# A change to a kernel

A Trainium2 kernel in raw Bass. Each change is traced through the code before it is run; then its result is given, and at the end why.

## The inputs

From the reference program:

~~~python
kernel_name = 'mk_cond_resid_d1_seqx_r2_0a40cd'
_drawn_inputs = setup_inputs
def setup_inputs(seed: int=0):
    np.random.seed(seed)
    _w = jnp.asarray
    def _rec_inputs():
        import jax
        import jax.numpy as jnp
        _rk = jax.random.key(seed)
        x = -0.000125 + 0.9999 * jax.random.normal(jax.random.fold_in(_rk, 1), (8, 512, 512), jnp.float32)
        _lenS = 512 - jax.random.randint(jax.random.fold_in(_rk, 7), (8,), 0, max(1, 512 // 4) + 1, jnp.int32)
        _lenS2 = 512 - jax.random.randint(jax.random.fold_in(_rk, 8), (8,), 0, max(1, 512 // 4) + 1, jnp.int32)
        cond_1024 = -0.00493535 + 1.00056 * jax.random.normal(jax.random.fold_in(_rk, 11), (8, 512), jnp.float32)
        return (x, cond_1024)
    x, cond_1024 = _rec_inputs()
    def _L0_cond_setup():
        import jax, jax.numpy as jnp
        import numpy as np
        INPUT_DIM = 512
        LATENT_DIM = 512
        key = jax.random.key(seed)
        ks = jax.random.split(key, 8)
        B, T = (64, 256)
        concat_dim = INPUT_DIM + LATENT_DIM
        s = lambda fan_in: 1.0 / np.sqrt(fan_in)
        return {'x': jax.random.normal(ks[0], (B, T, INPUT_DIM), dtype=jnp.float32), 'h0': jax.random.normal(ks[1], (B, LATENT_DIM), dtype=jnp.float32), 'w_W': jax.random.uniform(ks[2], (concat_dim, 2 * LATENT_DIM), jnp.float32, -s(concat_dim), s(concat_dim)), 'w_b': jax.random.uniform(ks[3], (2 * LATENT_DIM,), jnp.float32, -s(concat_dim), s(concat_dim)), 'wx_W': jax.random.uniform(ks[4], (INPUT_DIM, LATENT_DIM), jnp.float32, -s(INPUT_DIM), s(INPUT_DIM)), 'wx_b': jax.random.uniform(ks[5], (LATENT_DIM,), jnp.float32, -s(INPUT_DIM), s(INPUT_DIM)), 'wh_W': jax.random.uniform(ks[6], (LATENT_DIM, LATENT_DIM), jnp.float32, -s(LATENT_DIM), s(LATENT_DIM)), 'wh_b': jax.random.uniform(ks[7], (LATENT_DIM,), jnp.float32, -s(LATENT_DIM), s(LATENT_DIM))}
    _L0_cond_all = _L0_cond_setup()
    _L0_cond_in = {k: v for k, v in _L0_cond_all.items() if k in ('w_W', 'w_b', 'wx_W', 'wx_b', 'wh_W', 'wh_b')}
    del _L0_cond_all
    return {'x': x, 'cond_1024': cond_1024, 'L0_cond_w_W': _L0_cond_in['w_W'], 'L0_cond_w_b': _L0_cond_in['w_b'], 'L0_cond_wx_W': _L0_cond_in['wx_W'], 'L0_cond_wx_b': _L0_cond_in['wx_b'], 'L0_cond_wh_W': _L0_cond_in['wh_W'], 'L0_cond_wh_b': _L0_cond_in['wh_b']}
def setup_inputs(seed=0):
    import zlib
    import numpy as np
    out = dict(_drawn_inputs(seed))
    spreads = {}
    factors = {'L0_cond_w_b': 25.789, 'L0_cond_wx_b': 2.765, 'L0_cond_wh_b': 5.617}
    for name, (base, spread) in spreads.items():
        noise = np.random.default_rng([zlib.crc32(name.encode()), seed]).standard_normal(out[name].shape)
        drawn = base * np.exp(spread * noise) if base else spread * noise
        out[name] = jnp.asarray(drawn.astype(out[name].dtype))
    for name, factor in factors.items():
        out[name] = (out[name] * factor).astype(out[name].dtype)
    return out
~~~

## The kernel

This version passes the check below. Lines that stand in the diff are not repeated here, as marked.

~~~python
import concourse.bass as bass
# ... lines 2 to 152 stand in the diff
        @block.tensor
        def _(pe):
            def x_products(plan, i_next, unit0):
                for u, k in plan:
# ... lines 157 to 210 stand in the diff
            for s in range(STEPS):
                step(STEPS * (BLOCKS - 1), s)
# ... lines 213 to 236 stand in the diff
                act.activation(n_twice, m_pre[:, o, :, 1].unsqueeze(2).to_broadcast([P, HB, 2]), ACT.Tanh)\
# ... lines 238 to 279 stand in the diff
                other = bass.ds(act.snap((i + 1) % 2), 1)
                unit0 = act.snap(i * UNITS + UNITS)
                for s in range(STEPS):
                    step(t0, s, this, other, unit0, False)
            final = slice((BLOCKS - 1) % 2, (BLOCKS - 1) % 2 + 1)
            for s in range(STEPS):
# ... lines 286 to 378 stand in the diff
                    step(t0, i, s)
            for s in range(STEPS):
# ... lines 381 to 431 stand in the diff
    from concourse.bass_utils import run_bass_kernel_spmd
    x, cond = np.asarray(x), np.asarray(cond_1024)
    w_W, wx_W, wh_W = np.asarray(L0_cond_w_W), np.asarray(L0_cond_wx_W), np.asarray(L0_cond_wh_W)
    w_b, wx_b, wh_b = np.asarray(L0_cond_w_b), np.asarray(L0_cond_wx_b), np.asarray(L0_cond_wh_b)
    B, T, D = x.shape
    KC = D // P
    J = P // Q
    def by_partition(a, axis):
        a = np.moveaxis(a, axis, 0)
        a = a.reshape(J, KC, Q, *a.shape[1:]).swapaxes(1, 2)
        return a.reshape(P, KC, *a.shape[3:])
    def gates(rz, m):
# ... lines 444 to 459 stand in the diff
    args = {n: nc.dram_tensor(f"in_{n}", a.shape, F32, kind="ExternalInput").ap() for n, a in arrays.items()}
    out = nc.dram_tensor("out_h", (P, KC, T, B), F32, kind="ExternalOutput").ap()
    build(nc, out=out, **args)
    r = run_bass_kernel_spmd(nc, [{f"in_{n}": a for n, a in arrays.items()}], core_ids=[0])
    got = r.results[0]["out_h"]
    got = got.reshape(J, Q, KC, T, B).transpose(4, 3, 0, 2, 1)
    return np.ascontiguousarray(got.reshape(B, T, D))
~~~

## The check

Each version is built for the chip and then run in the instruction-level simulator with its race detector on. The run must end, and the outputs must be finite and agree with the reference within bounds. A version can fail by a data race, a semaphore race, a deadlock, NaN or inf, wrong values, a read of memory that it has not written, or a refusal by the build. The simulator fills memory that was never written with NaN and refuses most reads of bytes that still belong to an earlier tile. The race detector takes semaphore waits and drains, with what follows from them, as order. Queue order serves between TensorE's matmuls and transposes, except in the row-tile case below; on another engine it does not order a compute instruction's write after an earlier compute instruction's read, whatever the distance. It also counts as data races, when nothing orders them, two engines on one PSUM bank and 32-partition quadrant, reads included; two matmuls from different row tiles of one tiling mode into one bank and quadrant; and two Pool instructions in which different Q7 cores both read or both write the same 16 partitions, the cores being counted from each operand's start partition. A wait on an engine's compute instruction covers its earlier compute instructions. Most reads of SBUF or PSUM bytes last written under another tensor's name are refused, padding included.

## Change 1, to the kernel above

~~~diff
--- before.py
+++ after.py
@@ -2,151 +2,128 @@
 from concourse import mybir
 from contextlib import ExitStack
 F32 = mybir.dt.float32
-BF16 = mybir.dt.bfloat16
 ALU = mybir.AluOpType
 ACT = mybir.ActivationFunctionType
-AX = mybir.AxisListType
 P = 128
 Q = 32
 def build(nc, x, h0, w_h, w_x, b_x, b_h, out):
     KC, T, B = x.shape[1], x.shape[2], x.shape[3]
-    D = KC * P
     GATES = 3
     R, M, Z = range(GATES)
-    N = GATES * D
-    PARTS = 3
     HALVES = 2
     HC = KC // HALVES
     HB = HC * B
     STEPS = 16
     BLOCKS = T // STEPS
     TOK = STEPS * B
-    UNITS = GATES * KC
+    UNITS = HALVES * GATES * HC
     Y_HALF = STEPS // 2
     S = STEPS - 1
     TILES = P // Q
-    RM = 2 * P
+    COLS = GATES * P
     x_list = [(u, k) for u in range(UNITS) for k in range(KC)]
-    X_PER_STEP = len(x_list) // STEPS
-    X_PLAN = [x_list[X_PER_STEP * s:X_PER_STEP * (s + 1)] for s in range(STEPS)]
+    X_FROM = [-(-len(x_list) * s // (STEPS - 1)) for s in range(STEPS)] + [len(x_list)]
+    X_PLAN = [x_list[X_FROM[s]:X_FROM[s + 1]] for s in range(STEPS)]
     X_ENDS = [[u for u, k in plan if k == KC - 1] for plan in X_PLAN]
-    PITCH = B + Q
-    SLOTS = PARTS + 1
+    RM_A = (0, P, 0)
+    RMZ_B = (P, P + P // 2, 1)
+    Z_A = (2 * P + P // 2, P // 2, 2)
+    GROUP_BANKS = 3
+    WX_PARTS = 6
+    PAIR = 2
     TRI = 3
     REGION = HB * TRI
-    HALF = PARTS * REGION + 2
+    HALF = REGION + 2
     ctx = ExitStack()
     with ctx:
-        def sb(name, shape, dt):
+        def sb(name, shape, dt=F32):
             return ctx.enter_context(nc.sbuf_tensor(name, shape, dt))
         def sem(name):
             return ctx.enter_context(nc.semaphore(name))
         def halves(name):
             return [sem(f"{name}{o}") for o in range(HALVES)]
-        x_sb = sb("x_sb", [P, KC, T * B], F32)
-        wx = sb("wx", [P, KC, UNITS, P], F32)
-        wh_rest = sb("wh_rest", [P, KC, N], F32)
-        wh = sb("wh", [P, PARTS, KC, N], BF16)
-        bias_x = sb("bias_x", [P, UNITS], F32)
-        bias_h = sb("bias_h", [P, KC], F32)
-        xg = sb("xg", [P, 2, STEPS, GATES, KC, B], F32)
-        h_0 = sb("h_0", [P, KC, B], F32)
-        h = sb("h", [P, STEPS, HALVES, HALF], F32)
-        y = sb("y", [P, KC, STEPS, B], F32)
-        pre_r = sb("pre_r", [P, KC, B], F32)
-        pre_z = sb("pre_z", [P, HALVES, HC, B], F32)
-        m_by = sb("m_by", [P, HALVES, HB, 2], F32)
-        m_add = sb("m_add", [P, HALVES, HB, 2], F32)
-        m_pre = sb("m_pre", [P, HALVES, HB, 2], F32)
-        h_by = sb("h_by", [P, HALVES, HB, TRI], F32)
-        warm = sb("warm", [P, KC], F32)
+        x_sb = sb("x_sb", [P, KC, T * B])
+        wx = sb("wx", [P, UNITS, KC, P])
+        wh = sb("wh", [P, KC, TILES, COLS])
+        bias_x = sb("bias_x", [P, UNITS])
+        bias_h = sb("bias_h", [P, KC])
+        xg = sb("xg", [P, 2, STEPS, UNITS, B])
+        h_0 = sb("h_0", [P, KC, B])
+        h = sb("h", [P, STEPS, HALVES, HALF])
+        y = sb("y", [P, KC, STEPS, B])
+        turned = sb("turned", [P, HALVES, GATES, HC, Q])
+        add = sb("add", [P, 2, HALVES, GATES, HB, PAIR])
+        pre_r = sb("pre_r", [P, HALVES, HB])
+        pre_z = sb("pre_z", [P, HALVES, HB])
+        m_by = sb("m_by", [P, HALVES, HB, PAIR])
+        m_pre = sb("m_pre", [P, HALVES, HB, PAIR])
+        h_by = sb("h_by", [P, HALVES, HB, TRI])
+        warm = sb("warm", [P, KC])
         ps = ctx.enter_context(nc.psum_tensor("ps", [P, 8, 512], F32))
-        RM_BANK, R_TERMS, M_TERMS, Z_BANK, X_BANK = 0, 1, 2, 3, 5
-        def terms(g):
-            return ps[:, R_TERMS + g, 0:KC * PITCH].rearrange("p (c w) -> p c w", w=PITCH)
-        def mid(part, s, o):
-            at = 1 + part * REGION
-            return h[:, s, o, at:at + REGION].rearrange("p (i w) -> p i w", w=TRI)[:, :, 1]
-        h_bf = h[:, :, :, :].bitcast(BF16)
-        def mid_top(part, s, o):
-            at = 2 * (1 + part * REGION)
-            return h_bf[:, s, o, at:at + 2 * REGION].rearrange("p (i w) -> p i w", w=2 * TRI)[:, :, 3]
-        def parts_of(s, k):
+        X_BANK = 4
+        def h_of(s, k):
             o, ci = divmod(k, HC)
-            at = 2 * (1 + TRI * ci + 1) + 1
-            step = 2 * TRI * HC
-            return h_bf[:, s, o, at:at + step * (PARTS * B - 1) + 1:step]
-        def by_chunk(a, slot):
-            return a[:, :, :, slot].rearrange("p o (b c) -> p o c b", c=HC)
-        def z_slots(o):
-            return ps[:, Z_BANK + o, 0:HC * SLOTS * B].rearrange("p (c s b) -> p c s b", c=HC, s=SLOTS)
+            at = 1 + TRI * B * ci + 1
+            return h[:, s, o, at:at + TRI * (B - 1) + 1:TRI]
+        def product_of(o, g):
+            return turned[:, o, g, :, 0:B]
+        def x_of(par, o, g):
+            return add[:, par, o, g, :, 1].rearrange("p (c b) -> p c b", b=B)
         bias_loaded = sem("bias_loaded")
         h0_loaded = sem("h0_loaded")
-        wh_loaded = [sem(f"wh_loaded{k}") for k in range(KC)]
-        wx_loaded = sem("wx_loaded")
+        wh_loaded = sem("wh_loaded")
+        wx_loaded = [sem(f"wx_loaded{i}") for i in range(WX_PARTS)]
+        x0_loaded = sem("x0_loaded")
         x_loaded = sem("x_loaded")
         y_stored = sem("y_stored")
-        first_cut = [sem(f"first_cut{k}") for k in range(KC)]
-        next_cut = [sem(f"next_cut{k}") for k in range(KC)]
-        rest_left = [sem(f"rest_left{k}") for k in range(KC)]
         start_h = sem("start_h")
         ps_cleared = sem("ps_cleared")
         constants = sem("constants")
-        rm_done = sem("rm_done")
-        z_done = halves("z_done")
+        rm_a_done = sem("rm_a_done")
+        z_a_done = sem("z_a_done")
+        rmz_b_done = sem("rmz_b_done")
+        rm_a_turned = sem("rm_a_turned")
+        z_a_turned = sem("z_a_turned")
+        rmz_b_turned = sem("rmz_b_turned")
         x_product = sem("x_product")
-        r_turned = sem("r_turned")
-        m_turned = sem("m_turned")
-        r_summed = sem("r_summed")
-        hm_summed = sem("hm_summed")
+        r_summed = halves("r_summed")
         z_summed = halves("z_summed")
-        r_ready = sem("r_ready")
+        r_ready = halves("r_ready")
         z_ready = halves("z_ready")
         m_pre_ready = halves("m_pre_ready")
         tanh_ready = halves("tanh_ready")
-        h_written = halves("h_written")
-        rest1_written = halves("rest1_written")
         h_ready = halves("h_ready")
-        xr_placed = sem("xr_placed")
-        xz_placed = sem("xz_placed")
-        xm_placed = sem("xm_placed")
-        bh_placed = sem("bh_placed")
+        x_placed = sem("x_placed")
+        hm_ready = halves("hm_ready")
         xg_ready = sem("xg_ready")
         xg_turned = sem("xg_turned")
-        y_early = sem("y_early")
-        y_late = sem("y_late")
+        y_added = sem("y_added")
         block = ctx.enter_context(nc.Block())
         def held(eng, value):
             return value if isinstance(value, int) else eng.snap(value)
         @block.sync
         def _(sp):
             sp.sem_inc(y_stored, 16)
-            sp.dma_start(h_0[:, :, :], h0).then_inc(h0_loaded, 16)
-            sp.dma_start(bias_x[:, :], b_x).then_inc(bias_loaded, 16)
-            sp.dma_start(bias_h[:, :], b_h).then_inc(bias_loaded, 16)
             x_flat = x.rearrange("p c t b -> p c (t b)")
             out_flat = out.rearrange("p c t b -> p c (t b)")
-            def load_wh(k):
-                sp.dma_start(wh_rest[:, k, :], w_h[:, k, :]).then_inc(wh_loaded[k], 16)
-            for i in range(2):
-                sp.dma_start(x_sb[:, :, i * TOK:(i + 1) * TOK], x_flat[:, :, i * TOK:(i + 1) * TOK])\
-                    .then_inc(x_loaded, 16)
-            for k in range(KC // 2):
-                load_wh(k)
+            sp.dma_start(x_sb[:, :, 0:TOK], x_flat[:, :, 0:TOK]).then_inc(x0_loaded, 16)
+            for i in range(WX_PARTS):
+                us = slice(i * UNITS // WX_PARTS, (i + 1) * UNITS // WX_PARTS)
+                sp.dma_start(wx[:, us], w_x[:, us]).then_inc(wx_loaded[i], 16)
+                if i == 0:
+                    sp.dma_start(bias_x[:, :], b_x).then_inc(bias_loaded, 16)
+                    sp.dma_start(bias_h[:, :], b_h).then_inc(bias_loaded, 16)
+                    sp.dma_start(h_0[:, :, :], h0).then_inc(h0_loaded, 16)
             for k in range(KC):
-                sp.dma_start(wx[:, k, :, :], w_x[:, k, :, :]).then_inc(wx_loaded, 16)
-            for k in range(KC // 2, KC):
-                load_wh(k)
+                sp.dma_start(wh[:, k], w_h[:, k]).then_inc(wh_loaded, 16)
+            sp.dma_start(x_sb[:, :, TOK:2 * TOK], x_flat[:, :, TOK:2 * TOK]).then_inc(x_loaded, 16)
             with sp.Fori(2, BLOCKS) as i:
-                sp.wait_ge(x_loaded, sp.snap(i * 16))
+                sp.wait_ge(x_loaded, sp.snap(i * 16 - 16))
                 cols = bass.ds(sp.snap(i * TOK), TOK)
                 sp.dma_start(x_sb[:, :, cols], x_flat[:, :, cols]).then_inc(x_loaded, 16)
-            sp.wait_ge(x_loaded, BLOCKS * 16)
-            sp.sem_inc(x_loaded, 16)
+            sp.wait_ge(x_loaded, (BLOCKS - 1) * 16)
             with sp.Fori(0, BLOCKS) as i:
-                done = sp.snap(i + 2)
-                sp.wait_ge(y_early, done)
-                sp.wait_ge(y_late, done)
+                sp.wait_ge(y_added, sp.snap(i * STEPS + 2 * STEPS))
                 sp.dma_start(out_flat[:, :, bass.ds(sp.snap(i * TOK), TOK)],
                              y[:, :, :, :].rearrange("p c t b -> p c (t b)")).then_inc(y_stored, 16)
             sp.wait_ge(y_stored, 16 * (BLOCKS + 1))
@@ -157,54 +134,39 @@
                     if k == 0 and not (isinstance(unit0, int) and unit0 + u < 2):
                         pe.wait_ge(xg_ready, unit0 + (u - 1))
                     cols = slice(0, TOK) if isinstance(i_next, int) else bass.ds(i_next * TOK, TOK)
-                    mm = pe.matmul(ps[:, X_BANK + u % 2, 0:TOK], wx[:, k, u, :], x_sb[:, k, cols],
+                    if isinstance(i_next, int) and k == 0 and u * WX_PARTS % UNITS == 0:
+                        pe.wait_ge(wx_loaded[u * WX_PARTS // UNITS], 16)
+                    mm = pe.matmul(ps[:, X_BANK + u % 2, 0:TOK], wx[:, u, k, :], x_sb[:, k, cols],
                                    start=(k == 0), stop=(k == KC - 1))
                     if k == KC - 1:
                         mm.then_inc(x_product, 1)
-            def rm_products(ks, s):
-                for k in ks:
-                    for part in range(PARTS):
-                        for j in range(TILES):
-                            mm = pe.matmul(ps[Q * j:Q * j + PARTS * B, RM_BANK, 0:RM],
-                                           parts_of(s - 1 if s else S, k),
-                                           wh[:, part, k, j * RM:(j + 1) * RM],
-                                           start=(k == 0 and part == 0),
-                                           stop=(k == KC - 1 and part == PARTS - 1),
-                                           tile_position=(0, Q * j))
-                return mm
-            def z_products(o, s):
-                for ci in range(HC):
-                    col = 2 * D + (HC * o + ci) * P
-                    for k in range(KC):
-                        for part in range(PARTS):
-                            mm = pe.matmul(ps[:, Z_BANK + o, ci * SLOTS * B:(ci * SLOTS + PARTS) * B],
-                                           wh[:, part, k, col:col + P], parts_of(s - 1 if s else S, k),
-                                           start=(ci == 0 and k == 0 and part == 0),
-                                           stop=(ci == HC - 1 and k == KC - 1 and part == PARTS - 1),
-                                           skip_group_check=True)
+            def products(group, half, s):
+                at, cols, bank = group
+                for k in range(half * HC, (half + 1) * HC):
+                    for j in range(TILES):
+                        mm = pe.matmul(ps[Q * j:Q * j + B, bank, 0:cols], h_of(s - 1 if s else S, k),
+                                       wh[:, k, j, at:at + cols], start=(k == 0), stop=(k == KC - 1),
+                                       tile_position=(0, Q * j))
                 return mm
             def step(t0, s):
                 nxt = held(pe, t0 + (s + 1))
-                pe.wait_ge(m_turned, nxt)
                 pe.wait_ge(h_ready[0], nxt)
-                rm_products(range(HC), s)
+                products(RM_A, 0, s)
+                products(RMZ_B, 0, s)
                 pe.wait_ge(h_ready[1], nxt)
-                rm_products(range(HC, KC), s).then_inc(rm_done, 1)
-                pe.wait_ge(xz_placed, nxt)
-                for o in range(HALVES):
-                    z_products(o, s).then_inc(z_done[o], 1)
-            pe.wait_ge(x_loaded, 2 * 16)
-            pe.wait_ge(wx_loaded, KC * 16)
+                products(RM_A, 1, s).then_inc(rm_a_done, 1)
+                products(Z_A, 0, s)
+                products(Z_A, 1, s).then_inc(z_a_done, 1)
+                products(RMZ_B, 1, s).then_inc(rmz_b_done, 1)
+            pe.wait_ge(x0_loaded, 16)
             x_products(x_list, 0, 0)
-            for k in range(KC):
-                pe.wait_ge(first_cut[k], 1)
-                pe.wait_ge(next_cut[k], PARTS - 1)
+            pe.wait_ge(wh_loaded, KC * 16)
             pe.wait_ge(ps_cleared, 1)
             with nc.Fori(0, BLOCKS - 1, engines=(mybir.EngineType.PE,), hint_back_edge=True) as i:
                 t0 = pe.snap(i * STEPS)
                 nxt_block = pe.snap(i + 1)
                 unit0 = pe.snap(i * UNITS + UNITS)
-                pe.wait_ge(x_loaded, pe.snap(t0 + 3 * 16))
+                pe.wait_ge(x_loaded, pe.snap(i * 16 + 16))
                 for s in range(STEPS):
                     step(t0, s)
                     x_products(X_PLAN[s], nxt_block, unit0)
@@ -213,24 +175,20 @@
         @block.scalar
         def _(act):
             def empty(u, which, unit0):
-                g, c = divmod(u, KC)
                 act.wait_ge(bias_loaded, 2 * 16)
                 act.wait_ge(x_product, unit0 + (u + 1))
-                dst = xg[:, which, :, g, c, :].rearrange("p a t b -> p (a t) b")
+                dst = xg[:, which, :, u, :].rearrange("p a t b -> p (a t) b")
                 act.activation(dst, ps[:, X_BANK + u % 2, 0:TOK].rearrange("p (t b) -> p t b", b=B),
                                ACT.Identity, bias=bias_x[:, u:u + 1]).then_inc(xg_ready, 1)
-            def place_xr(which, s):
-                act.activation(terms(R)[:, :, 0:B], xg[:, which, s, R].rearrange("p a c b -> p (a c) b"), ACT.Copy)\
-                    .then_inc(xr_placed, 1)
-            def place_xz(which, s):
-                dst = ps[:, Z_BANK:Z_BANK + HALVES, 0:HC * SLOTS * B] \
-                    .rearrange("p o (c s b) -> p o c s b", c=HC, s=SLOTS)[:, :, :, PARTS, :]
-                src = xg[:, which, s, Z].rearrange("p a (o c) b -> p (a o) c b", c=HC)
-                act.activation(dst, src, ACT.Copy).then_inc(xz_placed, 1)
+            def place_x(which, s):
+                dst = add[:, s % 2].rearrange("p o g i w -> p (o g i) w")[:, :, 1]
+                act.activation(dst, xg[:, which, s].rearrange("p a u b -> p (a u b)"), ACT.Copy).then_inc(x_placed, 1)
+            def reset(o, nxt):
+                act.wait_ge(r_summed[o], nxt)
+                act.activation(m_by[:, o, :, 1], pre_r[:, o, :], ACT.Sigmoid).then_inc(r_ready[o], 1)
             def update(o, nxt):
                 act.wait_ge(z_summed[o], nxt)
-                act.activation(h_by[:, o, :, 2].rearrange("p (b c) -> p c b", c=HC), pre_z[:, o, :, :], ACT.Sigmoid)\
-                    .then_inc(z_ready[o], 1)
+                act.activation(h_by[:, o, :, 2], pre_z[:, o, :], ACT.Sigmoid).then_inc(z_ready[o], 1)
             def new(o, s, nxt):
                 act.wait_ge(m_pre_ready[o], nxt)
                 n_twice = h[:, s - 1 if s else S, o, 1:1 + REGION].rearrange("p (i w) -> p i w", w=TRI)[:, :, 0::2]
@@ -238,42 +196,27 @@
                     .then_inc(tanh_ready[o], 1)
             def step(t0, s, this, other, unit0, last):
                 nxt = held(act, t0 + (s + 1))
-                act.wait_ge(r_summed, nxt)
-                act.activation(by_chunk(m_by, 1), pre_r[:, :, :].rearrange("p (o c) b -> p o c b", c=HC), ACT.Sigmoid)\
-                    .then_inc(r_ready, 1)
+                reset(0, nxt)
                 update(0, nxt)
                 new(0, s, nxt)
+                reset(1, nxt)
                 update(1, nxt)
                 new(1, s, nxt)
                 if not last:
                     for u in X_ENDS[s]:
                         empty(u, other, unit0)
                 if s < S:
-                    place_xr(this, s + 1)
-                    place_xz(this, s + 1)
+                    place_x(this, s + 1)
                 elif not last:
                     act.wait_ge(xg_ready, unit0 + UNITS)
                     act.sem_inc(xg_turned, 1)
-                    place_xr(other, 0)
-                    place_xz(other, 0)
+                    place_x(other, 0)
             act.wait_ge(bias_loaded, 2 * 16)
             act.activation(warm[:, :], bias_h[:, :], ACT.Sigmoid)
-            act.wait_ge(ps_cleared, 1)
-            bh = bias_h[:, :].unsqueeze(2).to_broadcast([P, KC, B])
-            act.activation(terms(M)[:, :, 0:B], bh, ACT.Copy).then_inc(bh_placed, 1)
-            def cut_part(part, k):
-                act.wait_ge(rest_left[k], part)
-                act.activation(wh[:, part, k, :], wh_rest[:, k, :], ACT.Copy).then_inc(next_cut[k], 1)
-            for part, k in ((1, 0), (1, 1), (2, 0), (2, 1)):
-                cut_part(part, k)
-            cuts = {5: [(1, 2)], 8: [(1, 3), (2, 2)], 10: [(2, 3)]}
             for u in range(UNITS):
                 empty(u, slice(0, 1), 0)
-                for part, k in cuts.get(u, []):
-                    cut_part(part, k)
             act.wait_ge(xg_ready, UNITS)
-            place_xr(slice(0, 1), 0)
-            place_xz(slice(0, 1), 0)
+            place_x(slice(0, 1), 0)
             with nc.Fori(0, BLOCKS - 1, engines=(mybir.EngineType.Activation,), hint_back_edge=True) as i:
                 t0 = act.snap(i * STEPS)
                 this = bass.ds(act.snap(i % 2), 1)
@@ -286,93 +229,67 @@
                 step(STEPS * (BLOCKS - 1), s, final, None, None, True)
         @block.vector
         def _(dve):
-            def turn(g, done):
-                dve.transpose(terms(g)[:, :, B:B + Q],
-                              ps[:, RM_BANK, g * P:(g + 1) * P].rearrange("p (c q) -> p c q", q=Q)).then_inc(done, 1)
-            def summed(g):
-                return terms(g)[:, :, 0:(1 + PARTS) * B].rearrange("p c (s b) -> p c b s", b=B)
-            def sum_z(o, nxt):
-                dve.wait_ge(z_done[o], nxt)
-                dve.tensor_reduce(pre_z[:, o, :, :], z_slots(o).rearrange("p c s b -> p c b s"), AX.X, ALU.add)\
-                    .then_inc(z_summed[o], 1)
-            def mix_m(o):
+            def turn(bank, o, g0, g1):
+                cols = (g1 - g0) * HC * Q
+                return dve.transpose(turned[:, o, g0:g1].rearrange("p g c q -> p (g c) q"),
+                                     ps[:, bank, 0:cols].rearrange("p (c q) -> p c q", q=Q))
+            def sum_r(o, par, nxt):
+                dve.tensor_tensor(pre_r[:, o].rearrange("p (c b) -> p c b", b=B), product_of(o, R), x_of(par, o, R),
+                                  ALU.add).then_inc(r_summed[o], 1)
+            def sum_z(o, par, nxt):
+                dve.tensor_tensor(pre_z[:, o].rearrange("p (c b) -> p c b", b=B), product_of(o, Z), x_of(par, o, Z),
+                                  ALU.add).then_inc(z_summed[o], 1)
+            def mix_m(o, par, nxt):
+                dve.wait_ge(r_ready[o], nxt)
+                dve.wait_ge(hm_ready[o], nxt)
                 dve.tensor_tensor_scan(m_pre[:, o].rearrange("p i w -> p (i w)"),
                                        m_by[:, o].rearrange("p i w -> p (i w)"),
-                                       m_add[:, o].rearrange("p i w -> p (i w)"), 0.0, ALU.mult, ALU.add)\
+                                       add[:, par, o, M].rearrange("p i w -> p (i w)"), 0.0, ALU.mult, ALU.add)\
                     .then_inc(m_pre_ready[o], 1)
             def mix_h(o, s, nxt):
+                dve.wait_ge(tanh_ready[o], nxt)
                 dve.wait_ge(z_ready[o], nxt)
-                dve.wait_ge(tanh_ready[o], nxt)
                 dve.tensor_tensor_scan(h[:, s, o, 0:REGION], h_by[:, o].rearrange("p i w -> p (i w)"),
                                        h[:, s - 1 if s else S, o, 1:1 + REGION], 0.0, ALU.mult, ALU.add)\
-                    .then_inc(h_written[o], 1)
-            def write_rest1(o, s, nxt):
-                dve.wait_ge(h_written[o], nxt)
-                dve.tensor_tensor(mid(1, s, o), mid(0, s, o), mid_top(0, s, o), ALU.subtract)\
-                    .then_inc(rest1_written[o], 1)
-            def write_rest2(o, s, nxt):
-                dve.wait_ge(rest1_written[o], nxt)
-                dve.tensor_tensor(mid(2, s, o), mid(1, s, o), mid_top(1, s, o), ALU.subtract).then_inc(h_ready[o], 1)
+                    .then_inc(h_ready[o], 1)
             def step(t0, i, s):
                 nxt = held(dve, t0 + (s + 1))
-                if s == 0:
-                    dve.wait_ge(y_early, held(dve, i + 1))
-                if s == Y_HALF:
-                    dve.wait_ge(y_late, held(dve, i + 1))
-                dve.wait_ge(xr_placed, nxt)
-                dve.wait_ge(rm_done, nxt)
-                turn(R, r_turned)
-                turn(M, m_turned)
-                dve.wait_ge(r_turned, nxt)
-                dve.tensor_reduce(pre_r[:, :, :], summed(R), AX.X, ALU.add).then_inc(r_summed, 1)
-                dve.wait_ge(m_turned, held(dve, t0 + (s + 2)))
-                dve.tensor_reduce(by_chunk(m_add, 0), summed(M).rearrange("p (o c) b s -> p o c b s", c=HC),
-                                  AX.X, ALU.add).then_inc(hm_summed, 1)
-                sum_z(0, nxt)
-                dve.wait_ge(xm_placed, nxt)
-                dve.wait_ge(hm_summed, nxt)
-                dve.wait_ge(r_ready, nxt)
-                mix_m(0)
-                sum_z(1, nxt)
-                mix_m(1)
+                par = s % 2
+                if s % Y_HALF == 0:
+                    dve.wait_ge(y_added, held(dve, t0 + (s + Y_HALF)))
+                dve.wait_ge(rm_a_done, nxt)
+                turn(0, 0, R, Z).then_inc(rm_a_turned, 1)
+                dve.wait_ge(rm_a_turned, nxt)
+                dve.wait_ge(x_placed, nxt)
+                sum_r(0, par, nxt)
+                dve.wait_ge(z_a_done, nxt)
+                turn(2, 0, Z, GATES).then_inc(z_a_turned, 1)
+                mix_m(0, par, nxt)
+                dve.wait_ge(z_a_turned, nxt)
+                sum_z(0, par, nxt)
+                dve.wait_ge(rmz_b_done, nxt)
+                turn(1, 1, R, GATES).then_inc(rmz_b_turned, 1)
+                dve.wait_ge(rmz_b_turned, nxt)
+                sum_r(1, par, nxt)
                 mix_h(0, s, nxt)
-                write_rest1(0, s, nxt)
-                write_rest2(0, s, nxt)
+                sum_z(1, par, nxt)
+                mix_m(1, par, nxt)
                 mix_h(1, s, nxt)
-                write_rest1(1, s, nxt)
-                write_rest2(1, s, nxt)
-            dve.memset(ps[:, RM_BANK:M_TERMS + 1, :], 0.0).then_inc(ps_cleared, 1)
-            dve.memset(h[:, :, :, :], 0.0).then_inc(start_h, 1)
+            dve.memset(ps[:, 0:GROUP_BANKS, :], 0.0).then_inc(ps_cleared, 1)
             dve.memset(m_by[:, :, :, :], 0.0).then_inc(constants, 1)
             dve.memset(h_by[:, :, :, :], 0.0).then_inc(constants, 1)
+            dve.memset(h[:, :, :, :], 0.0).then_inc(start_h, 1)
             dve.wait_ge(constants, 2)
             dve.memset(h_by[:, :, :, 1], -1.0).then_inc(constants, 1)
             dve.wait_ge(constants, 3)
-            dve.sem_inc(m_turned, 1)
+            dve.wait_ge(ps_cleared, 1)
             dve.wait_ge(h0_loaded, 16)
             dve.wait_ge(start_h, 1)
             for o in range(HALVES):
-                dve.tensor_copy(mid(0, S, o).rearrange("p (b c) -> p c b", c=HC),
-                                h_0[:, HC * o:HC * (o + 1), :]).then_inc(start_h, 1)
-            dve.wait_ge(start_h, 3)
-            for o in range(HALVES):
-                dve.tensor_tensor(mid(1, S, o), mid(0, S, o), mid_top(0, S, o), ALU.subtract).then_inc(start_h, 1)
-            dve.wait_ge(start_h, 5)
-            for o in range(HALVES):
-                dve.tensor_tensor(mid(2, S, o), mid(1, S, o), mid_top(1, S, o), ALU.subtract).then_inc(h_ready[o], 1)
-            def take_off(part, k):
-                dve.tensor_tensor(wh_rest[:, k, :], wh_rest[:, k, :], wh[:, part, k, :], ALU.subtract)\
-                    .then_inc(rest_left[k], 1)
-            for k in range(KC):
-                dve.wait_ge(wh_loaded[k], 16)
-                dve.tensor_copy(wh[:, 0, k, :], wh_rest[:, k, :]).then_inc(first_cut[k], 1)
-                dve.wait_ge(first_cut[k], 1)
-                take_off(0, k)
-                if k % 2:
-                    for k1 in (k - 1, k):
-                        dve.wait_ge(next_cut[k1], 1)
-                        take_off(1, k1)
-            dve.wait_ge(bh_placed, 1)
+                for ci in range(HC):
+                    start = dve.tensor_copy(h_of(S, HC * o + ci), h_0[:, HC * o + ci, :])
+                    start.then_inc(h_ready[o] if ci == HC - 1 else start_h, 1)
+            dve.wait_ge(start_h, 1 + HALVES)
             with nc.Fori(0, BLOCKS - 1, engines=(mybir.EngineType.DVE,), hint_back_edge=True) as i:
                 t0 = dve.snap(i * STEPS)
                 for s in range(STEPS):
@@ -381,51 +298,37 @@
                 step(STEPS * (BLOCKS - 1), BLOCKS - 1, s)
         @block.gpsimd
         def _(pool):
-            def place_xm(which, s):
+            def hidden(o, par, nxt):
+                pool.wait_ge(rmz_b_turned if o else rm_a_turned, nxt)
+                pool.tensor_tensor(add[:, par, o, M, :, 0].rearrange("p (c b) -> p c b", b=B), product_of(o, M),
+                                   bias_h[:, HC * o:HC * (o + 1)].unsqueeze(2).to_broadcast([P, HC, B]), ALU.add)\
+                    .then_inc(hm_ready[o], 1)
+            def add_x(s, t0, nxt, after):
+                if s == 0:
+                    pool.wait_ge(y_stored, held(pool, t0 + 16))
+                pool.wait_ge(h_ready[0], after)
+                pool.wait_ge(h_ready[1], after)
+                at = s * B
+                cols = slice(t0 * B + at, t0 * B + at + B) if isinstance(t0, int) else bass.ds(t0 * B + at, B)
+                hs = h[:, s, :, 1:1 + REGION].rearrange("p o (c b w) -> p o c b w", b=B, w=TRI)[:, :, :, :, 1]
+                pool.tensor_tensor(y[:, :, s, :].rearrange("p (o c) b -> p o c b", c=HC),
+                                   x_sb[:, :, cols].rearrange("p (o c) b -> p o c b", c=HC), hs, ALU.add)\
+                    .then_inc(y_added, 1)
+            def step(t0, s):
+                nxt = held(pool, t0 + (s + 1))
                 for o in range(HALVES):
-                    placed = pool.tensor_copy(m_add[:, o, :, 1].rearrange("p (b c) -> p c b", c=HC),
-                                              xg[:, which, s, M, HC * o:HC * (o + 1), :]
-                                              .rearrange("p a c b -> p (a c) b"))
-                placed.then_inc(xm_placed, 1)
-            def add_x(s0, base, early_or_late):
-                cols = base + s0 * B
-                for c in range(KC):
-                    o, ci = divmod(c, HC)
-                    xs = x_sb[:, c, cols:cols + Y_HALF * B] if isinstance(cols, int) else \
-                        x_sb[:, c, bass.ds(cols, Y_HALF * B)]
-                    at = 1 + TRI * ci + 1
-                    hs = h[:, s0:s0 + Y_HALF, o, at:at + TRI * HC * (B - 1) + 1:TRI * HC]
-                    last = pool.tensor_tensor(y[:, c, s0:s0 + Y_HALF, :], xs.rearrange("p (t b) -> p t b", b=B), hs, ALU.add)
-                last.then_inc(early_or_late, 1)
-            def step(t0, s, this, other, unit0, last):
-                nxt = held(pool, t0 + (s + 1))
-                if s == S and not last:
-                    pool.wait_ge(xg_ready, unit0 + UNITS)
-                if s < S or not last:
-                    pool.wait_ge(m_pre_ready[0], nxt)
-                    pool.wait_ge(m_pre_ready[1], nxt)
-                    place_xm(this if s < S else other, (s + 1) % STEPS)
-                if s % Y_HALF == Y_HALF - 1:
-                    if s == Y_HALF - 1:
-                        pool.wait_ge(y_stored, held(pool, t0 + 16))
-                    pool.wait_ge(x_loaded, 16)
-                    pool.wait_ge(h_written[0], nxt)
-                    pool.wait_ge(h_written[1], nxt)
-                    add_x(s + 1 - Y_HALF, t0 * B, y_early if s < Y_HALF else y_late)
-            pool.sem_inc(y_early, 1)
-            pool.sem_inc(y_late, 1)
-            pool.wait_ge(xg_ready, UNITS)
-            place_xm(slice(0, 1), 0)
+                    hidden(o, s % 2, nxt)
+                add_x(s, t0, nxt, held(pool, t0 + (s + 2)))
+            pool.sem_inc(y_added, STEPS)
+            pool.wait_ge(bias_loaded, 2 * 16)
+            pool.wait_ge(x0_loaded, 16)
             with nc.Fori(0, BLOCKS - 1, engines=(mybir.EngineType.Pool,), hint_back_edge=True) as i:
                 t0 = pool.snap(i * STEPS)
-                this = bass.ds(pool.snap(i % 2), 1)
-                other = bass.ds(pool.snap((i + 1) % 2), 1)
-                unit0 = pool.snap(i * UNITS + UNITS)
                 for s in range(STEPS):
-                    step(t0, s, this, other, unit0, False)
-            final = slice((BLOCKS - 1) % 2, (BLOCKS - 1) % 2 + 1)
+                    step(t0, s)
+            pool.wait_ge(x_loaded, (BLOCKS - 1) * 16)
             for s in range(STEPS):
-                step(STEPS * (BLOCKS - 1), s, final, None, None, True)
+                step(STEPS * (BLOCKS - 1), s)
 def kernel(x, cond_1024, L0_cond_w_W, L0_cond_w_b, L0_cond_wx_W, L0_cond_wx_b, L0_cond_wh_W, L0_cond_wh_b):
     import numpy as np
     import concourse.bacc as bacc
@@ -444,16 +347,18 @@
         return [rz[..., 0:D], m, rz[..., D:2 * D]]
     rows_h = by_partition(np.stack(gates(w_W[D:], wh_W), 1), 0)
     rows_x = by_partition(np.stack(gates(w_W[:D], wx_W), 1), 0)
-    rm_cols = rows_h[:, :, 0:2].reshape(P, KC, 2, J, P).swapaxes(2, 3).reshape(P, KC, 2 * D)
-    z_cols = rows_h[:, :, 2].reshape(P, KC, J, KC, Q).swapaxes(2, 3).reshape(P, KC, D)
+    to_h = rows_h.reshape(P, KC, 3, J, 2, KC // 2, Q).transpose(0, 1, 3, 2, 4, 5, 6)
+    rm_a, rmz_b = to_h[:, :, :, 0:2, 0], to_h[:, :, :, :, 1]
+    z_a = to_h[:, :, :, 2, 0]
+    h_cols = np.concatenate([a.reshape(P, KC, J, -1) for a in (rm_a, rmz_b, z_a)], 3)
     arrays = {
         "x": np.ascontiguousarray(by_partition(x, 2).transpose(0, 1, 3, 2)),
         "h0": np.ascontiguousarray(by_partition(cond, 1)),
-        "w_h": np.ascontiguousarray(np.concatenate([rm_cols, z_cols], 2)),
-        "w_x": np.ascontiguousarray(rows_x.reshape(P, KC, 3, J, KC, Q).transpose(0, 1, 2, 4, 3, 5)
-                                    .reshape(P, KC, 3 * KC, P)),
-        "b_x": np.ascontiguousarray(by_partition(np.stack(gates(w_b, wx_b), 1), 0).transpose(0, 2, 1)
-                                    .reshape(P, 3 * KC)),
+        "w_h": np.ascontiguousarray(h_cols),
+        "w_x": np.ascontiguousarray(rows_x.reshape(P, KC, 3, J, 2, KC // 2, Q).transpose(0, 4, 2, 5, 1, 3, 6)
+                                    .reshape(P, 3 * KC, KC, P)),
+        "b_x": np.ascontiguousarray(by_partition(np.stack(gates(w_b, wx_b), 1), 0).reshape(P, 2, KC // 2, 3)
+                                    .transpose(0, 1, 3, 2).reshape(P, 3 * KC)),
         "b_h": np.ascontiguousarray(by_partition(wh_b, 0)),
     }
     nc = bacc.Bacc("TRN2", target_bir_lowering=False, num_devices=1)
~~~

### Trace

1. The hunks in order.
- Constants and buffers: the bf16 parts go. `UNITS` = 2·3·2 = 12 in (half, gate, chunk) order. Groups are RM_A (0,128,bank 0), RMZ_B (128,192,bank 1), Z_A (320,64,bank 2), and `X_BANK` = 4. New tensors are `turned` and `add`; `wx`, `wh`, `xg` and `h` change shape.
- Semaphores and SP: `x0_loaded`, six `wx_loaded`, one `wh_loaded`, `y_added` replacing early/late.
- PE: fp32 `products` in four column tiles.
- ACT: one `place_x`, two `reset`.
- DVE: three `turn`s per step, sums, two scans per half.
- Pool: `hidden`, and `add_x` per step.
- Host: layouts of `w_h`, `w_x`, `b_x`.

2. Shapes: B=8, T=512, KC=4, HC=2, HB=16, TOK=128, BLOCKS=32. `X_FROM` is ceil(48s/15) for s=0..15, then 48: 0, 4, 7, 10, ... 48, 48. All 48 pairs appear once; the last plan is empty. The larger buffers take 64 KiB (`x_sb`), 24 KiB each (`wx`, `wh`) and 12 KiB (`xg`), far from the limit.

3. Host layout against the device. `to_h` has axes P, KC, J, gate, half, chunk, Q. `rm_a` is 2·2·32 = 128 columns, `rmz_b` 192, `z_a` 64, concatenated in that order, so starts 0, 128, 320 match. A 32×32 block transpose sends PSUM row 32j+b, column q to partition 32j+q, column b, which is the `by_partition` placement. `w_x` via (0,4,2,5,1,3,6) is half, gate, chunk, KC, J·Q, and `b_x` uses the same unit order. Values land where `place_x` expects: (o g c) b equals (o g i).

4. SP and x loads. Block 0 has `x0_loaded`. Block 1 brings `x_loaded` to 16; loop i waits `i * 16 - 16` before loading block i, so i=2 waits 16 and i=31 waits 480. One transfer at a time counts on it. PE iteration i waits 16(i+1), which is block i+1. Does Pool read block i unloaded inside the loop? It waits `h_ready` of block i, which follows `rm_a_done`, which follows PE's wait in iteration i−1. Block 0 is covered by `x0_loaded`. `wx_loaded[u/2]` covers units 2i and 2i+1; `wh_loaded` is waited at its whole 64.

5. PE accumulation. RM_A half 0 opens bank 0, RMZ_B half 0 opens bank 1, then RM_A half 1 closes bank 0. Does one start wipe another group? The Trainium skill, PSUM page, limits the clear to one bank and the written quadrants; the groups are in different banks and the four j in different quadrants. All tiles have row 0, so no row-tile collision exists. Operands are fp32: 8 stationary columns, at most 192 moving columns, output start 32j equal to the tile column. Legal.

6. Rows 8 to 31 of each quadrant are read by `dve.transpose`. Who writes them? `dve.memset(ps[:, 0:GROUP_BANKS, :], 0.0)` covers banks 0 to 2, and PE waits `ps_cleared`. The same page says a first matmul clears bits and not data, so zeros remain; only columns 0:B are consumed anyway.

7. PSUM collisions. `turn(0,...)` reads bank 0 after `rm_a_done`, while PE works in banks 1 and 2. `turn(2,...)` follows `z_a_done`, with PE in bank 1. `turn(1,...)` follows `rmz_b_done`, with PE in 4 and 5. The next step writes bank 0 only after `pe.wait_ge(h_ready[0], nxt)`; the `mix_h(0)` that raises it comes after all three turns in DVE order. Closed by that wait. Banks 4 and 5 alternate under `xg_ready`: unit u waits for unit u−2 emptied.

8. Counts per step G. `h_ready` starts at 1 from the second copy of each half; step 0 waits 1, step 17 waits 18, step 511 waits 512. `x_placed` starts at 1 and gains one per step until the end. Done, turned, summed and ready counters gain one per step and are waited at G+1. Pool's `after` is G+2, one initial plus G+1 scans.

9. Deadlock within a step? DVE `mix_m(0)` needs `r_ready[0]` (ACT `reset(0)` after `sum_r(0)`) and `hm_ready[0]` (Pool after `rm_a_turned`). ACT then waits `z_summed[0]`, which DVE issues next, and runs `new(0)`. `reset(1)` needs `sum_r(1)`, which precedes `mix_h(0)`; `mix_h(0)` needs the tanh already reachable. `mix_m(1)` and `mix_h(1)` follow. Pool finishes G before `hidden` of G+1, and nothing of G needs that. No cycle.

10. Buffer reuse in `add`. `place_x` of step s+1 writes parity (s+1)%2, last read at step s−1. ACT has passed `m_pre_ready[1]` of step s, hence all DVE reads of s−1. Pool's column 0 write at G waits a turn of G, after the scan of G−2. R and Z column 0 stay unwritten, but `x_of` reads only column 1 and the scan reads only M. No NaN enters.

11. `turned` at G+1 against readers at G. M is read by Pool, and `mix_m` waited `hm_ready`. R is read by DVE, and `r_ready` returns through ACT. Z returns through `z_ready` in `mix_h`. Thus the DVE write-after-read is ordered by semaphores rather than queue order. The same chains order `pre_r`, `pre_z` and `m_by`; `m_pre` is ordered by `tanh_ready`.

12. `h`. The scan writes 3i+2 as the new state: factors (0, −1, z) and addends (n, h, n) give n+z(h−n). `h_of` reads 2+24ci+3b, the same place, reaching 47 of 50. ACT writes offsets 1+3i and 3+3i, which never hit 3i+2, so PE and Pool reading the prior slot are byte-disjoint from it. `h` is cleared before the copies under `start_h`.

13. Slot reuse against Pool. At G=16, DVE waits `y_added` 24: 16 initial plus 8 adds, so slots 0..7 have been read, exactly those written in steps 16..23. At G=24 it waits 32: 16 adds. At G=504, 512: 496 adds. SP waits 16i+32 for block i; Pool starts a block behind `y_stored` = 16(i+1). Closed.

14. `xg`. ACT reads block i+1 after `xg_ready` = 12i+24, matching 12 initially plus 12 per block. Rewriting the other half follows its `place_x` reads through `x_placed`, DVE, `r_summed`. `add_x` has three free dimensions per operand, all SBUF; Pool touches no PSUM. Each DVE two-input operation starts at partition 0.

15. Forecast: no fault found. The riskiest new access is `mix_h` overwriting an `h` slot that Pool now reads step by step; `dve.wait_ge(y_added, held(dve, t0 + (s + Y_HALF)))` meets the need with no slack lost. The version should pass.

Verdict before the run: it passes the check (chance of passing: 86 in 100).

### Result

The version passed the check. It also gave the right result on a Trainium2 chip.

## Why change 1 passed

A near version failed with a semaphore race:

~~~text
SemaphoreRace: SP (I-67) increments semaphore 109:x_loaded from 16 to 32 and is not ordered after PE (I-108)'s wait for it >= 16, which can be met by SP (I-53) (incremented it to 16) and also by this update: on hardware the wait may pass after either.
~~~

From that version to this one:

~~~diff
--- before.py
+++ after.py
@@ -74,4 +74,5 @@
         wh_loaded = sem("wh_loaded")
         wx_loaded = [sem(f"wx_loaded{i}") for i in range(WX_PARTS)]
+        x0_loaded = sem("x0_loaded")
         x_loaded = sem("x_loaded")
         y_stored = sem("y_stored")
@@ -106,5 +107,5 @@
             x_flat = x.rearrange("p c t b -> p c (t b)")
             out_flat = out.rearrange("p c t b -> p c (t b)")
-            sp.dma_start(x_sb[:, :, 0:TOK], x_flat[:, :, 0:TOK]).then_inc(x_loaded, 16)
+            sp.dma_start(x_sb[:, :, 0:TOK], x_flat[:, :, 0:TOK]).then_inc(x0_loaded, 16)
             for i in range(WX_PARTS):
                 us = slice(i * UNITS // WX_PARTS, (i + 1) * UNITS // WX_PARTS)
@@ -118,9 +119,8 @@
             sp.dma_start(x_sb[:, :, TOK:2 * TOK], x_flat[:, :, TOK:2 * TOK]).then_inc(x_loaded, 16)
             with sp.Fori(2, BLOCKS) as i:
-                sp.wait_ge(x_loaded, sp.snap(i * 16))
+                sp.wait_ge(x_loaded, sp.snap(i * 16 - 16))
                 cols = bass.ds(sp.snap(i * TOK), TOK)
                 sp.dma_start(x_sb[:, :, cols], x_flat[:, :, cols]).then_inc(x_loaded, 16)
-            sp.wait_ge(x_loaded, BLOCKS * 16)
-            sp.sem_inc(x_loaded, 16)
+            sp.wait_ge(x_loaded, (BLOCKS - 1) * 16)
             with sp.Fori(0, BLOCKS) as i:
                 sp.wait_ge(y_added, sp.snap(i * STEPS + 2 * STEPS))
@@ -159,5 +159,5 @@
                 products(Z_A, 1, s).then_inc(z_a_done, 1)
                 products(RMZ_B, 1, s).then_inc(rmz_b_done, 1)
-            pe.wait_ge(x_loaded, 16)
+            pe.wait_ge(x0_loaded, 16)
             x_products(x_list, 0, 0)
             pe.wait_ge(wh_loaded, KC * 16)
@@ -167,5 +167,5 @@
                 nxt_block = pe.snap(i + 1)
                 unit0 = pe.snap(i * UNITS + UNITS)
-                pe.wait_ge(x_loaded, pe.snap(i * 16 + 2 * 16))
+                pe.wait_ge(x_loaded, pe.snap(i * 16 + 16))
                 for s in range(STEPS):
                     step(t0, s)
@@ -322,10 +322,10 @@
             pool.sem_inc(y_added, STEPS)
             pool.wait_ge(bias_loaded, 2 * 16)
-            pool.wait_ge(x_loaded, 16)
+            pool.wait_ge(x0_loaded, 16)
             with nc.Fori(0, BLOCKS - 1, engines=(mybir.EngineType.Pool,), hint_back_edge=True) as i:
                 t0 = pool.snap(i * STEPS)
                 for s in range(STEPS):
                     step(t0, s)
-            pool.wait_ge(x_loaded, BLOCKS * 16)
+            pool.wait_ge(x_loaded, (BLOCKS - 1) * 16)
             for s in range(STEPS):
                 step(STEPS * (BLOCKS - 1), s)
~~~

The place most easily broken is the count on the first two x loads. SP starts the block 0 load and, without waiting for it, the block 1 load.

In the near version both raised `x_loaded` by 16, and PE began with `pe.wait_ge(x_loaded, 16)`. The message names I-108's wait for >= 16, met by I-53 (0 to 16) or also by I-67 (16 to 32). These are likely that wait and the two loads. The rule is the message's: a wait must not be one that an increment it did not count can also meet, when that increment is ordered neither after the wait nor after the increments that it counted. The Trainium skill's DMA page gives the chip's side: two DMAs in flight on one semaphore can fill a count before either has fully landed, hence one semaphore per in-flight slot.

Here `.then_inc(x0_loaded, 16)` gives block 0 its own semaphore, and PE and Pool wait on that. `x_loaded` then counts block 1 onward, one load in flight: `sp.wait_ge(x_loaded, sp.snap(i * 16 - 16))` waits 16 before load 2 and 480 before load 31, so its increments are ordered among themselves.

The kernel before the change also put two loads on `x_loaded`. `pe.wait_ge(x_loaded, 2 * 16)` protected it by asking for both, and Pool's wait of 16 came only after `m_pre_ready`, which follows from that PE wait.

The trace in hindsight. The forecast was right. Step 4 decided it: it gives block 0 to `x0_loaded`, recounts `x_loaded` as 16 for i=2 and 480 for i=31, and adds "One transfer at a time counts on it", which excludes the near version's race. It does not spell out why sharing would fail, and step 15 ranks the `h` slot overwrite as riskier. That overwrite is sound too: 24 at G=16 is 16 initial plus 8 adds.



The clean run settles, for the simulator, the orders argued in steps 7, 10, 11 and 13; the chip run gave the right result separately.

To carry over. When an early start waits for the first of two DMAs that are both in flight, check that each has its own semaphore, or that the wait asks for their full sum. After the split, recount every later wait on the shared counter.
